# A change to a kernel

A Trainium2 kernel in raw Bass. Each change is traced through the code before it is run; then its result is given, and at the end why.

## The inputs

From the reference program:

~~~python
kernel_name = 'mk_vit_tower_d1_tok_img1024_r4_3bfeac'
~~~

The reference program's inputs, by name, type and shape:

~~~text
x: float32 [16, 4, 128, 256]
L0_tok_w1: float32 [32, 128]
L0_tok_b1: float32 [32]
L0_tok_w2: float32 [512, 32]
L0_tok_b2: float32 [512]
L0_attn_W_qkv: float32 [768, 256]
L0_attn_b_qkv: float32 [768]
L0_attn_W_o: float32 [256, 256]
L0_attn_b_o: float32 [256]
L0_ffn_gate_w: float32 [64, 256]
L0_ffn_gate_bias: float32 [64]
L0_ffn_eg_w: float32 [64, 128, 256]
L0_ffn_eu_w: float32 [64, 128, 256]
L0_ffn_ed_w: float32 [64, 256, 128]
L0_ffn_sg_w: float32 [256, 256]
L0_ffn_su_w: float32 [256, 256]
L0_ffn_sd_w: float32 [256, 256]
~~~

## The kernel

This version passes the check below. Parts that the changes do not touch are left out, as marked.

~~~python
import concourse.bass as bass
from concourse import mybir
from contextlib import ExitStack
F32 = mybir.dt.float32
BF16 = mybir.dt.bfloat16
I32 = mybir.dt.int32
ALU = mybir.AluOpType
ACT = mybir.ActivationFunctionType
AX = mybir.AxisListType.X
SP, PE = mybir.EngineType.SP, mybir.EngineType.PE
P = 128
NB = 16
NG = 4
D = 256
KT = D // P
TOKENS = NB * P
HID = 32
HEADS, HD = 16, 16
GH = 4
NGRP = HEADS // GH
E, INTER, TOPK = 64, 128, 6
# ... lines 22 to 26 left out
SLOTS = E * REGION
ROW = D + 2 * TOPK + 1
W_AT, S_AT, ID_AT = D, D + TOPK, D + 2 * TOPK
NTILES = (TOKENS * TOPK - E) // P + E
U = 8
NT = -(-NTILES // U) * U
RING = 8
NACC = 4
WCOLS = KT * 2 * INTER + D
_at = 0
C_AT = {}
# ... lines 38 to 42 left out
def wait(eng, sem, n):
    if not isinstance(n, int) or n > 0:
        eng.wait_ge(sem, n)
def build(nc, x, w1t, b1, w2t, b2, wqkv, bqk, bv, wo, bo, gate, gbias, sgu, sd, wexp, const, out):
    ds = bass.ds
    slots_dram = nc.dram_tensor("slot_rows", (SLOTS + P, ROW), F32, kind="Internal").ap()
    acc_dram = [nc.dram_tensor(f"acc{a}", (TOKENS + P, D), F32, kind="Internal").ap() for a in range(NACC)]
    with ExitStack() as ctx:
# ... lines 51 to 57 left out
        def c(name, rows=P):
            at, n = C_AT[name]
            return const_sb[0:rows, at:at + n]
# ... lines 61 to 63 left out
        before_b = sb("before_b", [P, P], BF16)
        ones_b = sb("ones_b", [P, P], BF16)
# ... lines 66 to 71 left out
        wqkv_sb = sb("wqkv_sb", [P, KT, 3 * D])
        bqk_sb = sb("bqk_sb", [P, 4])
# ... lines 74 to 76 left out
        gate_sb = sb("gate_sb", [P, KT, E])
# ... lines 78 to 81 left out
        x_sb = sb("x_sb", [P, NB, NG, D])
# ... lines 83 to 88 left out
        h_all = sb("h_all", [P, NB, D])
        st = sb("st", [P, 2, 6])
        mv = sb("mv", [P, 2, 2])
        rs = sb("rs", [P, 4, 2])
        xn = sb("xn", [P, 2, D])
        xnt = sb("xnt", [P, 2, KT, P])
        qt = sb("qt", [P, 2, 2, P])
        kt = sb("kt", [P, 2, 2, P])
        kmask = sb("kmask", [P, 2, HEADS, P])
# ... lines 98 to 102 left out
        ot_sb = sb("ot_sb", [P, NGRP, P])
        rden = sb("rden", [P, HEADS])
        o_sb = sb("o_sb", [P, D])
        ont = sb("ont", [P, KT, P])
        row = sb("row", [P, 2, ROW])
        x2t = sb("x2t", [P, KT, P])
        gth = sb("gth", [P, E])
# ... lines 110 to 119 left out
        sel_b = sb("sel_b", [P, 2, E], BF16)
        selsum = sb("selsum", [P, E], BF16)
# ... lines 122 to 126 left out
        slot_ix = sb("slot_ix", [P, 2, TOPK], I32)
# ... lines 128 to 152 left out
        psS, psT, psO, psA, psX, psC = ps[0:2], ps[2:4], ps[4], ps[5], ps[6], ps[7]
        psG, psU, psD = ps[0:2], ps[2:4], ps[4:6]
        s = {}
        def S(name):
            if name not in s:
                s[name] = sem(name)
            return s[name]
        weights_in = [S(f"weights_in{i}") for i in range(15)]
        const_in = S("const_in")
# ... lines 162 to 172 stand in the diff
                     "t_chain", "t_count", "t_cum", "t_past", "t_rows", "t_rowf", "t_bcast", "tab_ready",
                     "pad_ready", "myslot_ready",
                     "xt_done", "xt_ready", "up_done", "silu_done", "h_ready", "h_turned", "ht_ready",
                     "down_done", "wt_done", "y_ready", "fin_chain", "fin_ready"):
            S(name)
        scattered = [S(f"scattered{i}") for i in range(2)]
# ... lines 179 to 185 left out
        CH = 4 * D
        NCH = TOKENS * D // P // CH
        fin_sb = flat.rearrange("p (i a n) -> p i a n", a=NACC, n=CH)
        block = ctx.enter_context(nc.Block())
# ... lines 190 to 199 stand in the diff
        def tile_loop(eng, step, first, last):
            for t in range(first, U):
                step(0, t, t)
            with eng.Fori(1, NT // U - 1) as i:
                for q in range(U):
                    step(i, q, U * i + q)
            for t in range(NT - U, last + 1):
                step(NT // U - 1, t - (NT - U), t)
        def loaded(src, engine, most):
            why = "the table's making bounds it for any counts"
            _, vals = nc.values_load_multi_w_load_instructions(src, engines=[engine], min_val=0, max_val=max(most),
# ... lines 211 to 214 left out
        def _(sp):
# ... lines 216 to 223 left out
            sp.dma_start(wqkv_sb[:], wqkv).then_inc(weights_in[4], 16)
            sp.dma_start(bqk_sb[:], bqk).then_inc(weights_in[5], 16)
            sp.dma_start(bv_sb[:], bv.to_broadcast([P, D])).then_inc(weights_in[6], 16)
            sp.dma_start(wo_sb[:], wo).then_inc(weights_in[7], 16)
            sp.dma_start(bo_sb[:], bo.to_broadcast([P, D])).then_inc(weights_in[8], 16)
            sp.dma_start(gbias_sb[:], gbias.to_broadcast([P, E])).then_inc(weights_in[9], 16)
            sp.dma_start(gate_sb[:], gate).then_inc(weights_in[10], 16)
# ... lines 231 to 239 left out
            sp.dma_start(slots_dram[SLOTS:SLOTS + P, :], c("pad")).then_inc(acc_zero, 16)
            sp.wait_ge(S("pad_ready"), 1)
            with sp.Fori(0, E // 4) as e:
                for at in loaded(pad_ix[0:1, ds(4 * e, 4)], SP, (SLOTS - P,) * 4):
                    sp.dma_start(slots_dram[ds(at, P), :], c("pad")).then_inc(padded, 16)
            sp.wait_ge(padded, 16 * E)
            sp.wait_ge(acc_zero, 16 * (NACC * 5 + 1))
            for par in range(2):
                sp.wait_ge(scattered[par], 16 * TOPK * NB // 2)
            sp.wait_ge(S("tab_ready"), 4)
            def load_tile(i, q, t):
                wait(sp, S("down_done"), t - RING + 1)
                at, slot, ex, fresh = loaded(tab_i[0:1, ds(t, 1), :].rearrange("p a b -> p (a b)"), SP,
# ... lines 253 to 255 left out
                wait(sp, added[q % NACC], 16 * ((U * i + q - q % NACC) // NACC - 1) if isinstance(i, int)
                     else 16 * (2 * i + q // NACC - 1))
                sp.dma_start(xring[:, q, :], slots_dram[ds(at, P), :]).then_inc(xt_in[q], 16)
# ... lines 259 to 274 left out
                sp.wait_ge(fin_out[k], 16 * NCH // 2)
        @block.gpsimd
        def _(pool):
            nc.gpsimd.memset(zeros, 0.0).then_inc(S("zeros_ready"), 1)
# ... lines 279 to 306 stand in the diff
                pool.wait_ge(S("y_ready"), t + 1)
                wait(pool, added[a], 16 * turn)
                pool.sem_inc(S("pool_step"), 1)
                nc.gpsimd.indirect_dma_start(
                    out=acc_dram[a],
                    out_offset=bass.IndirectOffsetOnAxis(ap=xring[:, q, ID_AT:ID_AT + 1].bitcast(I32), axis=0),
                    in_=y[:, a, :], in_offset=None, compute_op=ALU.add).then_inc(added[a], 16)
            tile_loop(pool, add_tile, 0, NT - 1)
        @block.scalar
        def _(act):
            for j in range(4):
                act.wait_ge(x_in[j], 16)
                for b in range(4 * j, 4 * j + 4, 2):
                    if b:
                        act.wait_ge(S("sum_act"), b // 2)
                    nc.scalar.activation(junk, x_sb[:, b, :, :].rearrange("p g d -> p (g d)"), ACT.Identity,
                                         accum_out=xsum[:, b:b + 1]).then_inc(S("sum_act"), 1)
            act.wait_ge(S("tok_hid"), 1)
            nc.scalar.activation(gel[:, 3, :], gel[:, 2, :], ACT.Tanh, scale=0.7978845608028654).then_inc(
                S("tok_tanh"), 1)
            act.wait_ge(S("tok_shift"), 1)
# ... lines 328 to 337 stand in the diff
                        last = nc.scalar.activation(prob[:, sp, j, :], psS[sp][:, j * P:(j + 1) * P], ACT.Exp,
                                                    bias=nmax[:, sp, j:j + 1], scale=HD ** -0.5)
                    last.then_inc(S("exp_done"), 1)
                def turn(g):
                    n, sp = NGRP * b + g, g % 2
                    act.wait_ge(S("prob_transposed"), n + 1)
# ... lines 344 to 392 stand in the diff
                    wait(act, S("sh_chain"), 2 * (j - 1) + m + 1)
                    nc.scalar.activation(sth[:, m, :], psG[m][:], ACT.Tanh, scale=0.5).then_inc(S("gu_tanh"), 1)
            def tile_step(i, q, t):
                u = t + 1
                if has(u, 0, NT - 1):
                    act.wait_ge(S("xt_done"), u + 1)
                    wait(act, S("up_done"), u - 1)
                    nc.scalar.copy(xt[:, (q + 1) % 2].rearrange("p a k -> p (a k)"),
                                   psT[(q + 1) % 2][:, 0:D]).then_inc(S("xt_ready"), 1)
                if has(t, 0, NT - 1):
                    act.wait_ge(S("up_done"), t + 1)
                    wait(act, S("h_ready"), t - 1)
                    nc.scalar.activation(silu[:, q % 2, :], psS[q % 2][:, 0:INTER], ACT.Silu).then_inc(
                        S("silu_done"), 1)
                if has(t - 1, 0, NT - 1):
                    act.wait_ge(S("h_turned"), t)
                    wait(act, S("down_done"), t - 2)
                    nc.scalar.copy(ht[:, (q + 1) % 2, :], ps[4 + (q + 1) % 2][:, 0:P]).then_inc(S("ht_ready"), 1)
            tile_loop(act, tile_step, -1, NT)
        @block.vector
        def _(dve):
            tok = [0]
            def link(ins, chain, base, count):
                count[0] += 1
                ins.then_inc(S(chain), 1)
                dve.wait_ge(S(chain), base + count[0])
            def start(chain):
                dve.sem_clear(S(chain))
# ... lines 421 to 425 left out
            nc.vector.tensor_copy(before_b[:], c("before"))
# ... lines 427 to 438 left out
            for j in range(4):
                dve.wait_ge(x_in[j], 16)
                for b in range(4 * j + 1, 4 * j + 4, 2):
                    nc.vector.reduce_sum(xsum[:, b:b + 1], x_sb[:, b, :, :].rearrange("p g d -> p (g d)"),
                                         axis=AX).then_inc(S("sum_dve"), 1)
# ... lines 444 to 450 left out
            nc.vector.tensor_tensor(gel[:, 2, :], gel[:, 0, :], gel[:, 1, :], ALU.mult).then_inc(S("tok_hid"), 1)
            dve.wait_ge(S("tok_tanh"), 1)
            nc.vector.scalar_tensor_tensor(out=gel[:, 4, :], in0=gel[:, 3, :], scalar=1.0, in1=gel[:, 0, :],
                                           op0=ALU.add, op1=ALU.mult).then_inc(S("tok_hid"), 1)
# ... lines 455 to 464 left out
            link(nc.vector.tensor_reduce(wsm[:, 1, :], wexpd[:], axis=AX, op=ALU.add), "tok_chain", 0, tok)
            link(nc.vector.reciprocal(wsm[:, 2, :], wsm[:, 1, :]), "tok_chain", 0, tok)
            link(nc.vector.tensor_tensor(wtok[:], wexpd[:], wsm[:, 2, :].unsqueeze(2).to_broadcast([P, NB, NG]),
                                         ALU.mult), "tok_chain", 0, tok)
            def image(t, img):
                return t[:, ds(img, 1), :].rearrange("p a d -> p (a d)")
            def mix(a, g):
                hb = image(h_all, a)
                xg = x_sb[:, ds(a, 1), g, :].rearrange("p a d -> p (a d)")
                wg = wtok[:, ds(a, 1), g:g + 1].rearrange("p a d -> p (a d)")
                if g == 0:
                    dve.sem_clear(S("mix_chain"))
                    nc.vector.tensor_scalar(hb, xg, wg, None, ALU.mult).then_inc(S("mix_chain"), 1)
                    return
# ... lines 479 to 487 stand in the diff
                dve.wait_ge(S("ln_chain"), base + k)
                def done(ins):
                    ins.then_inc(S("ln_chain"), 1)
                if k == 0:
                    done(nc.vector.tensor_scalar(v, mv[:, lo:hi, 1], EPS, None, ALU.add))
                elif k == 1:
                    done(nc.vector.tensor_single_scalar(z.bitcast(I32), v.bitcast(I32), 1, ALU.arith_shift_right))
                elif k == 2:
                    done(nc.vector.tensor_scalar(y.bitcast(I32), z.bitcast(I32), -1.0, float(0x5F3759DF), ALU.mult,
                                                 ALU.add))
                elif k in (3, 8):
                    done(nc.vector.tensor_tensor(r, y, y, ALU.mult))
                elif k in (4, 9):
                    done(nc.vector.tensor_tensor(r, r, v, ALU.mult))
                elif k == 5:
                    done(nc.vector.tensor_scalar(z, r, 0.375, -1.25, ALU.mult, ALU.add))
                elif k == 6:
                    done(nc.vector.tensor_tensor(z, z, r, ALU.mult))
                elif k == 7:
                    done(nc.vector.scalar_tensor_tensor(out=y, in0=z, scalar=1.875, in1=y, op0=ALU.add,
                                                        op1=ALU.mult))
                elif k == 10:
                    done(nc.vector.tensor_scalar(z, r, -0.5, 1.5, ALU.mult, ALU.add))
                elif k == ROOT:
                    done(nc.vector.tensor_tensor(y, y, z, ALU.mult))
            def apply(src, dst, which):
                return nc.vector.tensor_scalar(dst, src, mv[:, which, 0:1], rs[:, 1, which:which + 1],
                                               ALU.subtract, ALU.mult)
            def smax_of(b, g):
                n, sp = NGRP * b + g, g % 2
                dve.wait_ge(S("scores_done"), n + 1)
                nc.vector.tensor_reduce(smax[:, sp, :], psS[sp][:].rearrange("p (a k) -> p a k", a=GH), axis=AX,
                                        op=ALU.max).then_inc(S("max_done"), 1)
            def nmax_of(b, g):
                n, sp = NGRP * b + g, g % 2
                dve.wait_ge(S("max_done"), n + 1)
                wait(dve, S("exp_done"), n - 1)
                nc.vector.tensor_scalar(nmax[:, sp, :], smax[:, sp, :], -HD ** -0.5, None, ALU.mult).then_inc(
                    S("nmax_ready"), 1)
            def v_evac(a, q):
                dve.wait_ge(S("v_done"), a + 1)
                wait(dve, S("pv_done"), NGRP * (a - 1))
                nc.vector.tensor_tensor(vaug[:, q, :, 0:HD], psA[:, 0:D].rearrange("p (h d) -> p h d", d=HD),
                                        bv_sb[:].rearrange("p (h d) -> p h d", d=HD), ALU.add).then_inc(
                    S("v_ready"), 1)
# ... lines 533 to 543 left out
            ROUTE = 12
            def route(d, q, k):
# ... lines 546 to 558 left out
                if k == 1:
                    done(nc.vector.tensor_reduce(gmx[:, 0:EG], score[:].rearrange("p (g e) -> p g e", g=EG),
                                                 axis=AX, op=ALU.max))
# ... lines 562 to 575 left out
                elif k == 8:
                    nc.vector.tensor_scalar(sel_b[:, q, :], topr[:, 0:E], -BIG, None, ALU.is_equal).then_inc(
# ... lines 578 to 588 left out
            def place(d, q, k):
                if k == 0:
                    dve.sem_clear(S("d_chain"))
                    dve.wait_ge(S("pos_done"), d + 1)
                    nc.vector.tensor_tensor(key0[:], psC[:, 0:E], c("ebase"), ALU.add).then_inc(S("key_read"), 1)
                    nc.vector.tensor_tensor(selsum[:], selsum[:], sel_b[:, q, :], ALU.add).then_inc(
                        S("d_chain"), 1)
                elif k == 1:
                    dve.wait_ge(S("key_read"), d + 1)
                    nc.vector.tensor_tensor(key[:], key0[:], sel_b[:, q, :], ALU.mult).then_inc(S("d_chain"), 1)
                elif k == 2:
                    dve.wait_ge(S("d_chain"), 2)
                    nc.vector.max(key8[:], key[:]).then_inc(S("d_chain"), 1)
                elif k == 3:
                    dve.wait_ge(S("d_chain"), 3)
                    nc.vector.tensor_scalar(slot_ix[:, q, :], key8[:, 0:TOPK], 1.0, None, ALU.subtract)
                    nc.vector.tensor_scalar(row[:, q, S_AT:S_AT + TOPK], key8[:, 0:TOPK], 1.0, None, ALU.subtract)
                    for n in range(TOPK):
                        nc.vector.scalar_tensor_tensor(
                            out=wjunk[:, n, :], in0=key[:], scalar=key8[:, n:n + 1], in1=masked[:, q, 0:E],
                            op0=ALU.is_equal, op1=ALU.mult, accum_out=wraw[:, n:n + 1]).then_inc(S("d_chain"), 1)
                elif k == 4:
                    dve.wait_ge(S("d_chain"), 3 + TOPK)
# ... lines 612 to 704 stand in the diff
            dve.wait_ge(S("t_count"), 1)
            lt(nc.vector.tensor_scalar(cnt_i[:, 0:1], psX[0:E, 0:1], float(P - 1), None, ALU.add))
            lt(nc.vector.tensor_single_scalar(cnt_i[:, 1:2], cnt_i[:, 0:1], 7, ALU.arith_shift_right))
            lt(nc.vector.tensor_copy(nt_f[:, 1:2], cnt_i[:, 1:2]))
            nc.vector.tensor_scalar(nt_f[:, 2:3], nt_f[:, 1:2], 0.0, None, ALU.is_gt)
            lt(nc.vector.scalar_tensor_tensor(out=tab[:, 0, 0:E], in0=psX[0:1, E:2 * E], scalar=-1.0,
                                              in1=c("ebase", 1), op0=ALU.add, op1=ALU.add))
# ... lines 712 to 714 left out
            lt(nc.vector.tensor_copy(cum[:], psX[0:E, 0:1]))
# ... lines 716 to 734 left out
            nc.vector.tensor_scalar(myslot[:], psC[:, 0:NT], c("part"), None, ALU.add).then_inc(
                S("myslot_ready"), 1)
            dve.wait_ge(S("myslot_ready"), 1)
            for j in range(4):
                for m in range(2):
                    dve.wait_ge(S("gu_tanh"), 2 * j + m + 1)
                    nc.vector.scalar_tensor_tensor(out=sth[:, m, :], in0=sth[:, m, :], scalar=1.0, in1=psG[m][:],
                                                   op0=ALU.add, op1=ALU.mult).then_inc(S("sh_mul"), 1)
# ... lines 743 to 751 left out
                for n in range(4):
                    hb = h_all[:, 4 * j + n, :]
                    dve.wait_ge(S("shared_done"), 4 * j + n + 1)
                    nc.vector.tensor_tensor(hb, hb, psD[n % 2][:, 0:D], ALU.add).then_inc(S("h2_ready"), 1)
            def tile_step(i, q, t):
# ... lines 757 to 768 left out
                if has(v, 0, NT - 1):
                    dve.wait_ge(S("down_done"), t - 1)
                    dve.wait_ge(S("wt_done"), t - 1)
                    turn = (2 * i + (q - 2) // NACC)
                    wait(dve, added[a], 16 * turn)
                    nc.vector.tensor_scalar(y[:, a, :], ps[6 + q % 2][:, 0:D], wtile[:, a, :], None,
                                            ALU.mult).then_inc(S("y_ready"), 1)
            tile_loop(dve, tile_step, 0, NT + 1)
            for j in range(NCH):
# ... lines 778 to 782 left out
                nc.vector.tensor_tensor(f[0], f[0], f[1], ALU.add).then_inc(S("fin_chain"), 1)
                nc.vector.tensor_tensor(f[2], f[2], f[3], ALU.add).then_inc(S("fin_chain"), 1)
                dve.wait_ge(S("fin_chain"), base + 1)
                nc.vector.tensor_tensor(f[0], f[0], rest, ALU.add).then_inc(S("fin_chain"), 1)
                dve.wait_ge(S("fin_chain"), base + 3)
                nc.vector.tensor_tensor(f[0], f[0], f[2], ALU.add).then_inc(S("fin_ready"), 1)
        @block.tensor
        def _(pe):
            def mm(*a, **k):
                return nc.tensor.matmul(*a, **k)
            def both(dst, lhs, rhs):
                for k in range(KT):
                    last = mm(dst, lhs(k), rhs(k), start=k == 0, stop=k == KT - 1)
                return last
            pe.wait_ge(weights_in[0], 16)
            pe.wait_ge(S("sum_act"), NB // 2)
            pe.wait_ge(S("sum_dve"), NB // 2)
            mm(psA[0:HID, 0:NB], w1_sb[:], xsum[:], start=True, stop=True).then_inc(S("tok_h"), 1)
            pe.wait_ge(weights_in[2], 16)
            pe.wait_ge(S("tok_hid"), 2)
            for g in range(NG):
                last = mm(psA[:, g * NB:(g + 1) * NB], w2_sb[:, g, :], gel[:, 4, :], start=True, stop=True)
            last.then_inc(S("tok_w"), 1)
            for k in (4, 7, 10, 11, 12):
# ... lines 807 to 820 stand in the diff
                    pe.wait_ge(S("exp_done"), n + 1)
                    wait(pe, S("probt_ready"), n - 1)
                    for j in range(GH):
                        last = nc.tensor.transpose(psT[sp][:, j * P:(j + 1) * P], prob[:, sp, j, :], ident)
                    last.then_inc(S("prob_transposed"), 1)
# ... lines 826 to 833 stand in the diff
                    last.then_inc(S("pv_done"), 1)
                def two(dst, src, done):
# ... lines 836 to 901 stand in the diff
                        pe.wait_ge(S("sh_mul"), 2 * (j - 1) + m + 1)
                    else:
                        pe.wait_ge(S("sh_chain"), 2 * (j - 1) + m - 1)
                x4 = x_sb[:, 4 * j:4 * j + 4, 1, :]
                both((psG + psU)[m][:], lambda k: sgu_sb[:, k, m * P:(m + 1) * P],
                     lambda k: x4[:, :, k * P:(k + 1) * P]).then_inc(S("gu_done"), 1)
            def shared_down(j):
                pe.wait_ge(S("sh_chain"), 2 * j + 2)
                for n in range(4):
                    wait(pe, S("h2_ready"), 4 * j + n - 1)
                    both(psD[n % 2][:, 0:D], lambda k: sht[:, j % 2, k, n * P:(n + 1) * P],
                         lambda k: sd_sb[:, k, :]).then_inc(S("shared_done"), 1)
            pe.wait_ge(S("x2t_ready"), 2 * NB)
            pe.wait_ge(S("row_ready"), NB)
            mm(psX[0:E, 0:1], selsum[:], ones_b[:, 0:1], start=True, stop=True)
            mm(psX[0:1, E:2 * E], ones_b[:, 0:1], selsum[:], start=True, stop=True).then_inc(S("t_count"), 1)
            shared_up(0, 0)
            pe.wait_ge(S("t_rows"), 1)
            mm(psX[0:E, 0:1], upto_b[:], nt_b[:], start=True, stop=True).then_inc(S("t_cum"), 1)
            shared_up(0, 1)
            pe.wait_ge(S("t_rows"), 2)
            for k in range(3):
                last = mm(psX[0:1, k * NT:(k + 1) * NT], nt_f[:, k:k + 1], past[:], start=True, stop=True)
            last.then_inc(S("t_past"), 1)
            shared_up(0, 2)
            pe.wait_ge(S("t_rowf"), 1)
            mm(psC[:, 0:NT], ones_f[0:1, :], tab[:, 3, :], start=True, stop=True).then_inc(S("t_bcast"), 1)
# ... lines 929 to 940 left out
            def tile_step(i, q, t):
                u = t + 1
                if has(u, 0, NT - 1):
                    uq = (q + 1) % U
                    turn = i if q < U - 1 else i + 1
                    if isinstance(i, int) and t == -1:
                        turn = 0
                    pe.wait_ge(xt_in[uq], 16 * turn + 16)
                    wait(pe, S("xt_ready"), u - 1)
                    for k in range(KT):
                        last = nc.tensor.transpose(psT[uq % 2][:, k * P:(k + 1) * P],
# ... lines 952 to 978 left out
def kernel(x, L0_tok_w1, L0_tok_b1, L0_tok_w2, L0_tok_b2, L0_attn_W_qkv, L0_attn_b_qkv, L0_attn_W_o, L0_attn_b_o,
# ... lines 980 to 988 left out
    def put(name, v):
        at, n = C_AT[name]
# ... lines 991 to 1025 left out
~~~

## The check

Each version is built for the chip and then run in the instruction-level simulator with its race detector on. The run must end, and the outputs must be finite and agree with the reference within bounds. A version can fail by a data race, a semaphore race, a deadlock, NaN or inf, wrong values, a read of memory that it has not written, or a refusal by the build. The simulator fills memory that was never written with NaN and refuses most reads of bytes that still belong to an earlier tile. The race detector takes semaphore waits and drains, with what follows from them, as order. Queue order serves between TensorE's matmuls and transposes, except in the row-tile case below; on another engine it does not order a compute instruction's write after an earlier compute instruction's read, whatever the distance. It also counts as data races, when nothing orders them, two engines on one PSUM bank and 32-partition quadrant, reads included; two matmuls from different row tiles of one tiling mode into one bank and quadrant; and two Pool instructions in which different Q7 cores both read or both write the same 16 partitions, the cores being counted from each operand's start partition. A wait on an engine's compute instruction covers its earlier compute instructions. Most reads of SBUF or PSUM bytes last written under another tensor's name are refused, padding included.

## Change 1, to the kernel above

~~~diff
--- before.py
+++ after.py
@@ -162,11 +162,11 @@
         x_in = [S(f"x_in{i}") for i in range(4)]
         for name in ("consts_ready", "zeros_ready", "sum_act", "sum_dve", "tok_chain", "tok_hid", "tok_tanh", "tok_h",
                      "tok_w", "tok_shift", "tok_exp", "tok_ready",
-                     "mix_chain", "stats_ready", "ln1_done", "xn_transposed", "xnt_ready", "qk_done",
-                     "qk_ready", "kmask_ready", "v_done", "v_ready",
+                     "mix_chain", "ln1_done", "xn_transposed", "xnt_ready", "qk_done",
+                     "q_ready", "k_ready", "kmask_ready", "v_done", "v_ready",
                      "scores_done", "max_done", "nmax_ready", "exp_done", "prob_transposed", "probt_ready",
                      "pv_done", "ot_ready", "ot_turned", "c2_chain", "o_ready", "o_transposed", "ont_ready",
-                     "bias_added", "proj_done", "h1_ready", "ln_chain", "x2_ready", "x2_transposed", "x2t_ready",
+                     "bias_added", "proj_done", "ln_chain", "x2_ready", "x2_transposed", "x2t_ready",
                      "gate_done", "gate_tanh", "g_chain", "score_read", "sel_ready", "pos_done", "key_read", "d_chain",
                      "pool_step", "gu_done", "gu_tanh", "sh_chain", "sh_mul", "shared_done", "h2_ready",
                      "row_ready",
@@ -190,10 +190,10 @@
         def image_loop(eng, step, first, last):
             for b in range(first, 4):
                 step(b, b % 2)
-            with eng.Fori(2, 7) as i:
+            with eng.Fori(2, 6) as i:
                 for par in range(2):
                     step(2 * i + par, par)
-            for b in range(14, last + 1):
+            for b in range(12, last + 1):
                 step(b, b % 2)
         def has(b, lo=0, hi=NB - 1):
             return not isinstance(b, int) or lo <= b <= hi
@@ -279,28 +279,28 @@
             pool.wait_ge(const_in, 16)
             pool.wait_ge(weights_in[8], 16)
             def step(b, par):
-                d, a = b - 2, b + 1
-                if has(b):
-                    pool.wait_ge(S("ln1_done"), b + 1)
-                    hb = h_all[:, ds(b, 1), :].rearrange("p a d -> p (a d)")
+                v, a, d = b + 1, b + 2, b - 3
+                if has(v):
+                    pool.wait_ge(S("ln1_done"), v + 1)
+                    hb = h_all[:, ds(v, 1), :].rearrange("p a d -> p (a d)")
                     nc.gpsimd.tensor_tensor(hb, hb, bo_sb[:], ALU.add).then_inc(S("bias_added"), 1)
-                if has(a):
-                    q = 1 - par
-                    pool.wait_ge(S("qk_ready"), 4 * a + 4)
-                    wait(pool, S("scores_done"), NGRP * (a - 1))
-                    for m in range(2):
-                        nc.gpsimd.tensor_tensor(
-                            kmask[:, q, 8 * m:8 * m + 8, :],
-                            kt[:, q, m, :].unsqueeze(1).to_broadcast([P, 8, P]),
-                            c("head").unsqueeze(2).to_broadcast([P, 8, P]), ALU.mult).then_inc(S("kmask_ready"), 1)
                 if has(d):
                     pool.wait_ge(S("row_ready"), d + 1)
                     pool.sem_inc(S("pool_step"), 1)
                     for k in range(TOPK):
                         nc.gpsimd.indirect_dma_start(
-                            out=slots_dram, out_offset=bass.IndirectOffsetOnAxis(ap=slot_ix[:, par, k:k + 1], axis=0),
-                            in_=row[:, par, :], in_offset=None).then_inc(scattered[par], 16)
-            image_loop(pool, step, -1, NB + 1)
+                            out=slots_dram,
+                            out_offset=bass.IndirectOffsetOnAxis(ap=slot_ix[:, 1 - par, k:k + 1], axis=0),
+                            in_=row[:, 1 - par, :], in_offset=None).then_inc(scattered[1 - par], 16)
+                if has(a):
+                    pool.wait_ge(S("k_ready"), 2 * a + 2)
+                    wait(pool, S("scores_done"), NGRP * (a - 1))
+                    for m in range(2):
+                        nc.gpsimd.tensor_tensor(
+                            kmask[:, par, 8 * m:8 * m + 8, :],
+                            kt[:, par, m, :].unsqueeze(1).to_broadcast([P, 8, P]),
+                            c("head").unsqueeze(2).to_broadcast([P, 8, P]), ALU.mult).then_inc(S("kmask_ready"), 1)
+            image_loop(pool, step, -2, NB + 2)
             def add_tile(i, q, t):
                 a = q % NACC
                 turn = 2 * i + q // NACC
@@ -328,10 +328,9 @@
             nc.scalar.activation(wexpd[:], wshift[:], ACT.Exp).then_inc(S("tok_exp"), 1)
             act.wait_ge(weights_in[5], 16)
             def step(b, par):
-                a, cc = b + 1, b - 1
-                q = 1 - par
-                def exp(g):
-                    n, sp = NGRP * b + g, g % 2
+                a, cc, d, q = b + 2, b - 1, b - 2, 1 - par
+                def exp(img, g):
+                    n, sp = NGRP * img + g, g % 2
                     act.wait_ge(S("nmax_ready"), n + 1)
                     wait(act, S("prob_transposed"), n - 1)
                     for j in range(GH):
@@ -344,49 +343,58 @@
                     wait(act, S("pv_done"), n - 1)
                     nc.scalar.copy(probt[:, sp].rearrange("p a k -> p (a k)"), psT[sp][:]).then_inc(
                         S("probt_ready"), 1)
-                if has(cc):
-                    act.wait_ge(S("pv_done"), NGRP * (cc + 1))
-                    wait(act, S("ot_turned"), cc)
-                    nc.scalar.copy(ot_sb[:].rearrange("p a k -> p (a k)"), psO[:]).then_inc(S("ot_ready"), 1)
-                if has(b):
-                    exp(0)
-                if has(a):
-                    act.wait_ge(S("xn_transposed"), a + 1)
-                    wait(act, S("v_done"), a - 1)
-                    nc.scalar.copy(xnt[:, q].rearrange("p a k -> p (a k)"), psA[:, 0:D]).then_inc(S("xnt_ready"), 1)
+                def project(m, dst, ready):
+                    nc.scalar.activation(dst[:, par, m % 2, :], psA[:, m * P:(m + 1) * P], ACT.Identity,
+                                         bias=bqk_sb[:, m:m + 1]).then_inc(S(ready), 1)
                 if has(b):
                     turn(0)
-                    exp(1)
+                    exp(b, 1)
+                    turn(1)
+                if has(d):
+                    act.wait_ge(S("x2_transposed"), d + 1)
+                    wait(act, S("gate_done"), d)
+                    nc.scalar.copy(x2t[:].rearrange("p a k -> p (a k)"), psX[:, 0:D]).then_inc(S("x2t_ready"), 1)
                 if has(cc):
                     act.wait_ge(S("o_transposed"), cc + 1)
                     wait(act, S("proj_done"), cc)
                     nc.scalar.copy(ont[:].rearrange("p a k -> p (a k)"), psC[:, 0:D]).then_inc(S("ont_ready"), 1)
-                if has(a):
-                    act.wait_ge(S("qk_done"), a + 1)
+                if has(d):
+                    nc.scalar.copy(x_sb[:, ds(d, 1), 1, :].rearrange("p a d -> p (a d)"), psX[:, 0:D]).then_inc(
+                        S("x2t_ready"), 1)
+                if has(b):
+                    exp(b, 2)
+                if has(a):
+                    act.wait_ge(S("xn_transposed"), a + 1)
+                    wait(act, S("v_done"), a - 1)
+                    nc.scalar.copy(xnt[:, par].rearrange("p a k -> p (a k)"), psA[:, 0:D]).then_inc(
+                        S("xnt_ready"), 1)
+                if has(b):
+                    turn(2)
+                if has(d):
+                    act.wait_ge(S("gate_done"), d + 1)
+                    wait(act, S("score_read"), d)
+                    nc.scalar.activation(gth[:], psX[:, 0:E], ACT.Tanh, scale=0.5).then_inc(S("gate_tanh"), 1)
+                if has(b):
+                    exp(b, 3)
+                if has(a):
+                    act.wait_ge(S("qk_done"), 2 * a + 1)
+                    wait(act, S("kmask_ready"), 2 * (a - 1))
+                    for m in (2, 3):
+                        project(m, kt, "k_ready")
+                if has(b):
+                    turn(3)
+                if has(b + 1):
+                    exp(b + 1, 0)
+                if has(b):
+                    act.wait_ge(S("pv_done"), NGRP * (b + 1))
+                    wait(act, S("ot_turned"), b)
+                    nc.scalar.copy(ot_sb[:].rearrange("p a k -> p (a k)"), psO[:]).then_inc(S("ot_ready"), 1)
+                if has(a):
+                    act.wait_ge(S("qk_done"), 2 * a + 2)
                     wait(act, S("scores_done"), NGRP * (a - 1))
-                    wait(act, S("kmask_ready"), 2 * (a - 1))
-                    for m in range(4):
-                        dst = (qt if m < 2 else kt)[:, q, m % 2, :]
-                        nc.scalar.activation(dst, psA[:, m * P:(m + 1) * P], ACT.Identity,
-                                             bias=bqk_sb[:, m:m + 1]).then_inc(S("qk_ready"), 1)
-                if has(b):
-                    turn(1)
-                if has(cc):
-                    act.wait_ge(S("x2_transposed"), cc + 1)
-                    wait(act, S("gate_done"), cc)
-                    nc.scalar.copy(x2t[:].rearrange("p a k -> p (a k)"), psX[:, 0:D]).then_inc(S("x2t_ready"), 1)
-                    nc.scalar.copy(x_sb[:, ds(cc, 1), 1, :].rearrange("p a d -> p (a d)"), psX[:, 0:D]).then_inc(
-                        S("x2t_ready"), 1)
-                if has(b):
-                    exp(2)
-                    turn(2)
-                    exp(3)
-                    turn(3)
-                if has(cc):
-                    act.wait_ge(S("gate_done"), cc + 1)
-                    wait(act, S("score_read"), cc)
-                    nc.scalar.activation(gth[:], psX[:, 0:E], ACT.Tanh, scale=0.5).then_inc(S("gate_tanh"), 1)
-            image_loop(act, step, -1, NB)
+                    for m in (0, 1):
+                        project(m, qt, "q_ready")
+            image_loop(act, step, -2, NB + 1)
             for j in range(4):
                 for m in range(2):
                     act.wait_ge(S("gu_done"), 4 * j + m + 1)
@@ -479,9 +487,6 @@
                 dve.wait_ge(S("mix_chain"), g)
                 nc.vector.scalar_tensor_tensor(out=hb, in0=xg, scalar=wg, in1=hb, op0=ALU.mult,
                                                op1=ALU.add).then_inc(S("mix_chain"), 1)
-            def stats(src, which, chain, n):
-                dve.wait_ge(S(chain), n)
-                nc.vector.bn_stats(st[:, which, :], src).then_inc(S("stats_ready"), 1)
             ROOT = 11
             def root(k, lo, hi, base):
                 v, y, r, z = (rs[:, n, lo:hi] for n in range(4))
@@ -612,93 +617,97 @@
                     nc.vector.tensor_scalar(row[:, q, W_AT:W_AT + TOPK], wraw[:], tinv[:, q:q + 1], None,
                                             ALU.mult).then_inc(S("row_ready"), 1)
             dve.wait_ge(weights_in[6], 16)
-            def first_norm(a, q):
-                for g in range(NG):
-                    mix(a, g)
-                dve.sem_clear(S("ln_chain"))
-                stats(image(h_all, a), 0, "mix_chain", NG)
-                dve.wait_ge(S("stats_ready"), a + 1)
-                nc.vector.bn_aggr(mv[:, 0, :], st[:, 0, :]).then_inc(S("ln_chain"), 1)
-                for k in range(ROOT + 1):
-                    root(k, 0, 1, 1)
-                dve.wait_ge(S("ln_chain"), ROOT + 2)
-                apply(image(h_all, a), xn[:, q, :], 0).then_inc(S("ln1_done"), 1)
-            first_norm(0, 0)
             def step(b, par):
-                a, cc, d, q = b + 2, b - 1, b - 2, 1 - par
-                if has(b):
-                    smax_of(b, 0)
-                if has(a):
-                    mix(a, 0)
-                if has(b):
-                    nmax_of(b, 0)
-                if has(a):
-                    mix(a, 1)
-                if has(b):
-                    smax_of(b, 1)
-                if has(a):
-                    mix(a, 2)
-                if has(b):
-                    nmax_of(b, 1)
+                a, v, cc, d, e, q = b + 3, b + 1, b - 1, b - 2, b - 3, 1 - par
+                if has(e):
+                    place(e, q, 0)
                 if has(cc):
                     den_of(cc)
-                if has(a):
-                    mix(a, 3)
+                if has(e):
+                    place(e, q, 1)
                 if has(cc):
                     normalise(cc)
+                if has(e):
+                    place(e, q, 2)
+                if has(b):
+                    smax_of(b, 2)
+                if has(e):
+                    place(e, q, 3)
+                if has(b):
+                    nmax_of(b, 2)
+                if has(e):
+                    place(e, q, 4)
+                if has(a):
+                    mix(a, 0)
+                if has(v):
+                    v_evac(v, q)
+                if has(a):
+                    mix(a, 1)
+                if has(b):
+                    smax_of(b, 3)
+                if has(a):
+                    mix(a, 2)
+                if has(b):
+                    nmax_of(b, 3)
+                if has(a):
+                    mix(a, 3)
                 lo, hi = 0 if has(a) else 1, 2 if has(cc) else 1
+                ln = [0]
+                def norm_step(ins):
+                    ins.then_inc(S("ln_chain"), 1)
+                    ln[0] += 1
                 if hi > lo:
                     dve.sem_clear(S("ln_chain"))
+                if has(d):
+                    route(d, par, 0)
                 if has(a):
                     dve.wait_ge(S("mix_chain"), NG)
-                    nc.vector.bn_stats(st[:, 0, :], image(h_all, a)).then_inc(S("ln_chain"), 1)
+                    norm_step(nc.vector.bn_stats(st[:, 0, :], image(h_all, a)))
+                if has(d):
+                    route(d, par, 1)
+                if has(v):
+                    smax_of(v, 0)
+                if has(d):
+                    route(d, par, 2)
+                if has(v):
+                    nmax_of(v, 0)
+                if has(d):
+                    route(d, par, 3)
+                    route(d, par, 4)
                 if has(cc):
                     dve.wait_ge(S("proj_done"), cc + 1)
                     dve.wait_ge(S("bias_added"), cc + 1)
-                    nc.vector.tensor_tensor(image(h_all, cc), image(h_all, cc), psC[:, D:2 * D], ALU.add).then_inc(
-                        S("h1_ready"), 1)
-                    if has(d):
-                        route(d, par, 0)
-                    dve.wait_ge(S("h1_ready"), cc + 1)
-                    if has(a):
-                        dve.wait_ge(S("ln_chain"), 1)
-                    nc.vector.bn_stats(st[:, 1, :], image(h_all, cc)).then_inc(S("ln_chain"), 1)
-                elif has(d):
-                    route(d, par, 0)
-                n = hi - lo
+                    norm_step(nc.vector.tensor_tensor(image(h_all, cc), image(h_all, cc), psC[:, D:2 * D], ALU.add))
+                if has(d):
+                    route(d, par, 5)
+                if has(cc):
+                    dve.wait_ge(S("ln_chain"), ln[0])
+                    norm_step(nc.vector.bn_stats(st[:, 1, :], image(h_all, cc)))
+                if has(d):
+                    route(d, par, 6)
+                at = ln[0]
                 for w in range(lo, hi):
-                    dve.wait_ge(S("ln_chain"), n)
-                    nc.vector.bn_aggr(mv[:, w, :], st[:, w, :]).then_inc(S("ln_chain"), 1)
+                    dve.wait_ge(S("ln_chain"), at)
+                    norm_step(nc.vector.bn_aggr(mv[:, w, :], st[:, w, :]))
+                at = ln[0]
                 for k in range(ROOT + 1):
-                    if has(d):
-                        route(d, par, k + 1)
-                    if n:
-                        root(k, lo, hi, 2 * n)
+                    if has(d) and k + 7 <= ROUTE:
+                        route(d, par, k + 7)
+                    if hi > lo:
+                        root(k, lo, hi, at)
+                    if has(v) and k == 7:
+                        smax_of(v, 1)
+                    if has(v) and k == 9:
+                        nmax_of(v, 1)
                 if has(cc):
-                    dve.wait_ge(S("ln_chain"), 2 * n + ROOT + 1)
+                    dve.wait_ge(S("ln_chain"), at + ROOT + 1)
                     wait(dve, scattered[q], 8 * TOPK * (cc - q))
                     apply(image(h_all, cc), row[:, q, 0:D], 1).then_inc(S("x2_ready"), 1)
                 if has(a):
-                    dve.wait_ge(S("ln_chain"), 2 * n + ROOT + 1)
+                    dve.wait_ge(S("ln_chain"), at + ROOT + 1)
                     wait(dve, S("xn_transposed"), a - 1)
-                    apply(image(h_all, a), xn[:, par, :], 0).then_inc(S("ln1_done"), 1)
-                if has(b):
-                    smax_of(b, 2)
-                    nmax_of(b, 2)
-                if has(b + 1):
-                    v_evac(b + 1, q)
-                if has(d):
-                    place(d, par, 0)
-                if has(b):
-                    smax_of(b, 3)
-                if has(d):
-                    place(d, par, 1)
-                if has(b):
-                    nmax_of(b, 3)
-                if has(d):
-                    for k in range(2, 5):
-                        place(d, par, k)
-            image_loop(dve, step, -1, NB + 1)
+                    apply(image(h_all, a), xn[:, q, :], 0).then_inc(S("ln1_done"), 1)
+            image_loop(dve, step, -3, NB + 2)
             tn = [0]
             def lt(ins):
                 link(ins, "t_chain", 0, tn)
@@ -807,14 +816,16 @@
                 pe.wait_ge(weights_in[k], 16)
             pe.wait_ge(S("consts_ready"), 1)
             def step(b, par):
-                a, cc, d, q = b + 1, b - 1, b - 2, 1 - par
-                def scores(g):
-                    n, sp = NGRP * b + g, g % 2
-                    pe.wait_ge(S("kmask_ready"), 2 * b + 2)
+                a, v, cc, d, e, q = b + 2, b + 1, b - 1, b - 2, b - 3, 1 - par
+                def scores(img, g, p):
+                    n, sp = NGRP * img + g, g % 2
+                    if g == 0:
+                        pe.wait_ge(S("kmask_ready"), 2 * img + 2)
+                        pe.wait_ge(S("q_ready"), 2 * img + 2)
                     wait(pe, S("exp_done"), n - 1)
                     mm(psS[sp][:], ident_b[:], causal_b[:].rearrange("p a k -> p (a k)"), start=True, stop=False)
-                    mm(psS[sp][:], qt[:, par, g // 2, :],
-                       kmask[:, par, GH * g:GH * g + GH, :].rearrange("p a k -> p (a k)"),
+                    mm(psS[sp][:], qt[:, p, g // 2, :],
+                       kmask[:, p, GH * g:GH * g + GH, :].rearrange("p a k -> p (a k)"),
                        start=False, stop=True).then_inc(S("scores_done"), 1)
                 def turn(g):
                     n, sp = NGRP * b + g, g % 2
@@ -826,8 +837,9 @@
                 def pv(g):
                     n, sp = NGRP * b + g, g % 2
                     pe.wait_ge(S("probt_ready"), n + 1)
-                    pe.wait_ge(S("v_ready"), b + 1)
-                    wait(pe, S("ot_ready"), b)
+                    if g == 0:
+                        pe.wait_ge(S("v_ready"), b + 1)
+                        wait(pe, S("ot_ready"), b)
                     for j in range(GH):
                         last = mm(psO[32 * j:32 * j + 32, g * P:(g + 1) * P], vaug[:, par, GH * g + j, :],
                                   probt[:, sp, j, :], start=True, stop=True)
@@ -836,66 +848,75 @@
                     for k in range(KT):
                         last = nc.tensor.transpose(dst[:, k * P:(k + 1) * P], src[:, k * P:(k + 1) * P], ident)
                     last.then_inc(S(done), 1)
-                if has(b):
-                    scores(0)
-                    scores(1)
+                def project(which):
+                    for m in which:
+                        last = both(psA[:, m * P:(m + 1) * P], lambda k: wqkv_sb[:, k, m * P:(m + 1) * P],
+                                    lambda k: xnt[:, par, k, :])
+                    last.then_inc(S("qk_done"), 1)
+                if has(e):
+                    pe.wait_ge(S("sel_ready"), e + 1)
+                    mm(psC[:, 0:E], before_b[:], sel_b[:, q, :], start=True, stop=False)
+                    mm(psC[:, 0:E], ones_b[:], selsum[:], start=False, stop=True).then_inc(S("pos_done"), 1)
+                if has(b):
+                    turn(0)
                 if has(cc):
                     pe.wait_ge(S("ot_ready"), cc + 1)
-                    wait(pe, S("gate_tanh"), cc)
+                    wait(pe, S("gate_tanh"), cc - 1)
                     for g in range(NGRP):
                         last = nc.tensor.transpose(psX[:, g * P:(g + 1) * P], ot_sb[:, g, :], ident)
                     last.then_inc(S("ot_turned"), 1)
+                if has(b):
+                    scores(b, 2, par)
+                    pv(0)
+                if has(v):
+                    wait(pe, S("q_ready"), 2 * v + 2)
+                    both(psA[:, 0:D], lambda k: xnt[:, q, k, :], lambda k: wqkv_sb[:, k, 2 * D:3 * D]).then_inc(
+                        S("v_done"), 1)
+                if has(d):
+                    pe.wait_ge(S("x2_ready"), d + 1)
+                    wait(pe, S("o_ready"), cc + 1 if not isinstance(cc, int) else min(cc + 1, NB))
+                    two(psX, row[:, par, :], "x2_transposed")
+                if has(b):
+                    turn(1)
+                    scores(b, 3, par)
+                if has(cc):
+                    pe.wait_ge(S("o_ready"), cc + 1)
+                    wait(pe, S("key_read"), e + 1)
+                    two(psC, o_sb, "o_transposed")
+                if has(b):
+                    pv(1)
                 if has(a):
                     pe.wait_ge(S("ln1_done"), a + 1)
                     wait(pe, S("v_ready"), a)
-                    two(psA, xn[:, q, :], "xn_transposed")
-                if has(b):
-                    turn(0)
-                if has(cc):
-                    pe.wait_ge(S("o_ready"), cc + 1)
-                    wait(pe, S("key_read"), cc - 1)
-                    two(psC, o_sb, "o_transposed")
-                if has(b):
-                    pv(0)
-                if has(a):
-                    pe.wait_ge(S("xnt_ready"), a + 1)
-                    for m in range(4):
-                        last = both(psA[:, m * P:(m + 1) * P], lambda k: wqkv_sb[:, k, m * P:(m + 1) * P],
-                                    lambda k: xnt[:, q, k, :])
-                    last.then_inc(S("qk_done"), 1)
+                    two(psA, xn[:, par, :], "xn_transposed")
+                if has(d):
+                    pe.wait_ge(S("x2t_ready"), 2 * d + 2)
+                    both(psX[:, 0:E], lambda k: x2t[:, k, :], lambda k: gate_sb[:, k, :]).then_inc(
+                        S("gate_done"), 1)
+                if has(b):
+                    turn(2)
+                if has(v):
+                    scores(v, 0, q)
+                if has(b):
+                    pv(2)
                 if has(cc):
                     pe.wait_ge(S("ont_ready"), cc + 1)
+                    wait(pe, S("x2_ready"), cc)
                     both(psC[:, D:2 * D], lambda k: ont[:, k, :], lambda k: wo_sb[:, k, :]).then_inc(
                         S("proj_done"), 1)
-                if has(b):
-                    scores(2)
-                    turn(1)
-                    pv(1)
-                    scores(3)
-                if has(d):
-                    pe.wait_ge(S("sel_ready"), d + 1)
-                    wait(pe, S("h1_ready"), d + 2 if not isinstance(d, int) else min(d + 2, NB))
-                    mm(psC[:, 0:E], before_b[:], sel_b[:, par, :], start=True, stop=False)
-                    mm(psC[:, 0:E], ones_b[:], selsum[:], start=False, stop=True).then_inc(S("pos_done"), 1)
-                if has(cc):
-                    pe.wait_ge(S("x2_ready"), cc + 1)
-                    two(psX, row[:, q, :], "x2_transposed")
-                if has(b):
-                    turn(2)
-                    pv(2)
-                if has(a):
-                    pe.wait_ge(S("qk_ready"), 4 * a + 4)
-                    both(psA[:, 0:D], lambda k: xnt[:, q, k, :], lambda k: wqkv_sb[:, k, 2 * D:3 * D]).then_inc(
-                        S("v_done"), 1)
+                if has(a):
+                    pe.wait_ge(S("xnt_ready"), a + 1)
+                    project((2, 3))
                 if has(b):
                     turn(3)
-                if has(cc):
-                    pe.wait_ge(S("x2t_ready"), 2 * cc + 2)
-                    both(psX[:, 0:E], lambda k: x2t[:, k, :], lambda k: gate_sb[:, k, :]).then_inc(
-                        S("gate_done"), 1)
+                if has(v):
+                    scores(v, 1, q)
                 if has(b):
                     pv(3)
-            image_loop(pe, step, -1, NB + 1)
+                if has(a):
+                    pe.wait_ge(S("k_ready"), 2 * a + 2)
+                    project((0, 1))
+            image_loop(pe, step, -2, NB + 2)
             def shared_up(j, m):
                 if j:
                     if m < 2:
~~~

### Trace

1. Hunks in order.
 - Names: `stats_ready`, `h1_ready` and `qk_ready` go; `q_ready` and `k_ready` come.
 - `image_loop`: `Fori(2, 6)`, tail from 12.
 - Pool: bias on b+1, scatter on b-3, kmask on b+2.
 - ACT: `a` becomes b+2, `d` b-2; q and k projections split; `exp(b + 1, 0)` moves ahead; psA, psC, psX, psT, psO.
 - DVE: `stats` and `first_norm` go; lookahead b+3, `place` on b-3; `ln_chain` is counted by `ln`.
 - PE: `e` = b-3, `v` = b+1; scores 0 and 1 of the next image move ahead; `qk_done` rises twice per image.

2. Loop coverage. `tile_loop` shows that `Fori` excludes its end, so `Fori(2, 6)` gives b = 4..11 and the tail starts at 12. Inside, a = b+3 is at most 14 and e at least 1, so skipping `has` for expressions is sound. DVE runs -3..18 (a=0 at -3, e=15 at 18), PE and Pool -2..18, ACT -2..17 (d=15 at 17). Every image gets every stage once. Python gives -3 % 2 = 1, so the parities hold.

3. Do the first trips start? DVE at -3 mixes image 0 and applies it to `xn[:, q]`, q=0. PE at -2, a=0, par=0, waits `ln1_done` 1 and reads `xn[:, 0]`. It waits `xnt_ready` 1, projects k (`qk_done` 1), then waits `k_ready` 2 and projects q (`qk_done` 2). ACT waits 1 and 2 in that order. Pool at -2 builds `kmask[:, 0]`. At b=-1, PE waits `q_ready` 2, makes v, then scores(0,0) and scores(0,1); DVE evacuates v, and ACT ends with exp(0,0).

4. Middle trip b=6: can the queues block each other? PE starts with pos(3), wanting `sel_ready` 4 from DVE at b=5. turn(0) wants `exp_done` 25, issued by ACT at the end of b=5. ot_turned(5) wants `ot_ready` 6, also from there. DVE can then do `den_of(5)` and `normalise(5)`, having only place(3,0) and (3,1) first, fed by pos(3). The wait for `o_ready` 6 before x2 transpose 4 follows ot_turned, so no cycle forms there. v(7) wants `q_ready` 16, set by ACT at b=5.
 ACT's turn(1) then meets PE's turn(1). ACT's `x2t`, `ont` and second `x2t` copies follow PE's two transposes. xn transpose 8 wants `v_ready` 8: DVE's `v_evac(7)` needs v(7), already issued, and smax/nmax(6,2), fed by scores(6,2).

5. The rest of b=6. Gate wants `x2t_ready` 10. PE turn(2) wants exp(6,2), ahead of ACT's xnt copy. scores(7,0) wants `kmask_ready` 16, made by Pool at b=5, and `exp_done` 27. pv(2) follows ACT turn(2), itself after the xnt copy fed earlier. ACT gth needs the gate, already issued. k projection (`qk_done` 17) precedes PE's turn(3). scores(7,1) wants `exp_done` 28, exp(6,3). The q projection wants `k_ready` 18, before ACT's turn(3). ACT's exp(7,0) wants DVE's nmax(7,0), placed after route 2; route 0 needs gth, issued earlier. smax(7,1) at root step 7 needs scores(7,1), which waits nothing later on DVE. All of it proceeds.

6. Last trips. At b=15 v is 16, so the lookahead stops. At b=17, `cc` is 16 and `min(cc + 1, NB)` caps the `o_ready` wait at 16. At b=18 only pos(15), place(15) and the last scatter remain. No wait exceeds its total.

7. Bank psC without `h1_ready`. Could pos at b=6 overwrite while DVE still reads `psC[:, D:2*D]` for h1(4) at b=5? The h1 add counts on `ln_chain`, `dve.wait_ge(S("ln_chain"), ln[0])` follows, and `sel_ready` comes from route 8, after route 6. So `sel_ready` 4 implies the add. At b=2 there is no pos: the next write is `two(psC, o_sb, ...)`, waiting `o_ready` 2, given by a DVE instruction after h1(0). That also closes it. pos against place: `wait(pe, S("key_read"), e + 1)` precedes o_transposed; proj waits `ont_ready`.

8. Bank psX. ot_turned(cc) waits `gate_tanh` cc-1: at b=6 that is 4, images 0..3, and d=3 was the last gate, at b=5. x2 transpose waits `o_ready`, so normalise has read. The gate overwrites psX only after both x2t copies. At b=2 ot_turned(1) has no gate wait; PE's o_transposed at b=1 already waited `o_ready` 1, covering DVE's reads.

9. Bank psA. Sequence: xn transpose, ACT copy, k projection, ACT read, q projection after `k_ready`, ACT read, v after `q_ready`, DVE read, next transpose after `v_ready` a. Each writer has a wait on the last reader. The start flags clear bits of the bank, but each group is complete before the next opens, which the Trainium skill's PSUM page permits.

10. Buffer reuse at b=6, a=8. `qt[:, 0]` waits `scores_done` 28, covering image 6. `kt[:, 0]` waits `kmask_ready` 14, images 0..6. `kmask[:, 0]` waits 28 too. `xnt[:, 0]` waits `v_done` 7, image 6. `xn[:, 1]` for image 9 waits `xn_transposed` 8, image 7. `vaug[:, 1]` for image 7 waits `pv_done` 24, image 5. psS at scores(n) waits exp n-2, which followed smax n-2 through `nmax_ready`.

11. Rows and scatter. x2 apply(5) writes `row[:, 1, 0:D]` after `scattered[1]` reaches 8*6*4 = 192 = two images (1, 3) at 96. Image 3's scatter is Pool's at b=6, ahead of kmask; it needs `row_ready` 4 from place(3,4), issued earlier by DVE. No deadlock, and all six DMAs are counted in full.

12. `ln_chain` counts. Both present: stats 1, add 2, wait 2, stats 3, both aggregates wait 3 and reach 5, root step k waits 5+k, applies wait 17. Only a: 1, 2, root from 2. Only cc: 1, 2, 3. Each clear follows the previous step's final wait, and all increments are DVE's own. `mix_chain` clears after its wait for NG.

13. DVE hazards by interleaving. Rewriting `smax[:, sp]` after nmax n reads it: nmax n+1 waits `max_done` n+2, an instruction after nmax n, so it is covered. route now finishes as 0..6 then 7..12. place(e) uses the other parity of `masked`, `tinv` and `sel_b` from route(d). `selsum` is rewritten after pos_done, and the next pos waits a later DVE instruction. Some route and normalise lines are left out; their arguments and relative order within an image stay the same.

14. Tail. PE waits `x2t_ready` 32 and `row_ready` 16; the first follows all ACT attention reads, the second DVE's last psC read. Banks are free for the shared part. No new operand puts Pool on PSUM.

15. Nothing found stays open. The riskiest new access is pos writing psC after `h1_ready` was removed, closed by the `ln_chain` wait ahead of route 8's `sel_ready`. Residual doubt lies in the unseen route and normalise lines. The forecast is a pass.

Verdict before the run: it passes the check (chance of passing: 85 in 100).

### Result

The version passed the check.

## Why change 1 passed

A near version failed with a data race:

~~~text
PsumBankConflict: PSUM bank conflict (core 0): Activation READ(ps5) and the earlier PE WRITE(ps5) both use PSUM bank 5, partitions 0-31, and nothing orders them: the earlier instruction is PE instruction #15 and engine Activation is only synchronized with PE instructions through #11.
Prior Instruction I-4539 :  PE Matmult out=[dt.float32@ps5_set+128:[[512, 128], [1, 128]]] in=[dt.float32@xnt_set+128:[[512, 128], [1, 128]], dt.float32@wqkv_sb_set+896:[[1536, 128], [1, 128]]] start_tensor_calc=False stop_tensor_calc=True tile_size=(128, 128) tile_position=(0, 0)  update:S[qk_done]++1
[cut]
~~~

From that version to this one:

~~~diff
--- before.py
+++ after.py
@@ -915,4 +915,5 @@
                     pv(3)
                 if has(a):
+                    pe.wait_ge(S("k_ready"), 2 * a + 2)
                     project((0, 1))
             image_loop(pe, step, -2, NB + 2)
~~~

PE projects k and then q into one bank, psA (`ps5`). `project((2, 3))` fills two column blocks, ACT reads them after `act.wait_ge(S("qk_done"), 2 * a + 1)`, and `project((0, 1))` then writes the other two. The columns are disjoint, but the check counts two engines on one bank and quadrant, and the skill's PSUM page says the same of the chip. What holds the q matmuls back is `pe.wait_ge(S("k_ready"), 2 * a + 2)`: `k_ready` rises once per k activation, so both reads have finished.

The near version lacks only that line. Its message fits: the PE write at `wqkv_sb_set+896` is 768 + 128, that is k=1, m=1, the last q matmul, instruction #15. Activation is ordered only through #11, four matmuls earlier, the last of the k group. The reader is likely a k activation, since the message gives only `READ(ps5)`.

Before the change, all four blocks were projected under one `qk_done` and read after it, with v waiting for all four `qk_ready` increments, so no write ran beside those reads. Splitting the group created the need for this wait. Elsewhere in psA, v waits `q_ready` and the next transpose waits `v_ready`.

The trace in hindsight. Step 9 decided it: "q projection after `k_ready`" is the line that the near version lacks. Step 15 ranked the psC write by pos as riskiest; the near run exposed psA, which step 9 had closed.

Step 14 is false where it says `x2t_ready` 32 "follows all ACT attention reads". ACT's `gth` activation of image 15 reads psX after both x2t copies. It is `row_ready` 16 that should cover it, through `gate_tanh`, route and place; the line where DVE waits on `gate_tanh` is left out.

Step 3 is wrong in its last clause: at b=-1 ACT does not end with exp(0,0), because `a` is 1 there and the q activations of image 1 follow it. Nothing in the forecast rests on that.

The recounted thresholds of steps 4, 5, 8, 10, 11 and 12 hold. Step 13 rested on left-out route and normalise lines; the pass settles that doubt for the simulator only.

To carry over. When one group of matmuls into a PSUM bank is split so that another engine reads the first part before the second is issued, check that TensorE waits on that reader's completion before it writes the same bank and quadrant again, even at disjoint columns.
